# A change to a kernel

A Trainium2 kernel in raw Bass. Each change is traced through the code before it is run; then its result is given, and at the end why.

## The inputs

The reference program's inputs, by name, type and shape:

~~~text
L0_attn_u: float32 [4, 1024, 256]
L0_attn_log_neg_real: float32 [64]
L0_attn_imag: float32 [64]
L0_attn_B_mat: float32 [64, 256]
L0_attn_C_mat: float32 [256, 64]
L0_attn_D: float32 [256]
L0_attn_gamma: float32 [256]
L0_attn_beta: float32 [256]
L0_ffn_gate_w: float32 [64, 256]
L0_ffn_gate_bias: float32 [64]
L0_ffn_eg_w: float32 [64, 128, 256]
L0_ffn_eu_w: float32 [64, 128, 256]
L0_ffn_ed_w: float32 [64, 256, 128]
L0_ffn_sg_w: float32 [256, 256]
L0_ffn_su_w: float32 [256, 256]
L0_ffn_sd_w: float32 [256, 256]
L1_attn_Wq: float32 [256, 1024]
L1_attn_bq: float32 [1024]
L1_attn_Wk: float32 [256, 1024]
L1_attn_bk: float32 [1024]
L1_attn_Wv: float32 [256, 1024]
L1_attn_bv: float32 [1024]
L1_attn_Wo: float32 [1024, 256]
L1_attn_bo: float32 [256]
L1_ffn_w_gate: int32 [768, 256]
L1_ffn_w_up: int32 [768, 256]
L1_ffn_w_down: int32 [256, 768]
~~~

## The kernel

This version passes the check below. Parts that the changes do not touch are left out, as marked.

~~~python
from contextlib import ExitStack
import concourse.bass as bass
from concourse import mybir
ALU = mybir.AluOpType
ACT = mybir.ActivationFunctionType
AX = mybir.AxisListType
F32 = mybir.dt.float32
BF16 = mybir.dt.bfloat16
I32 = mybir.dt.int32
P = 128
BATCH, SEQ, D = 4, 1024, 256
T = BATCH * SEQ
NT = T // P
DC = D // P
NS = 64
E, GROUPS, TOPG, TOPK = 64, 8, 4, 6
EG = E // GROUPS
INTER = 128
NSH = 2
SLOT_BLOCKS = T * TOPK // P + E
SLOTS = SLOT_BLOCKS * P
FILLS, ZERO_ROW = 16, 1024
H, C = 16, 64
HC = H * C
HID = 768
HT = HID // P
EPS = 1e-5
LOG_SEQ = 10
TWO_PI_HI, TWO_PI_MID, TWO_PI_LO = 6.28125, 0.0019350051879882812, 3.019916050561733e-07
ROUND_MAGIC = 12582912.0
INV_TWO_PI = 0.15915494309189535
def view(ap, dims, offset=0):
    return bass.AP(tensor=ap.tensor, offset=ap.offset + offset, ap=[list(ap.ap[0])] + [list(d) for d in dims])
def wait(eng, sem, value):
    if isinstance(value, int) and value <= 0:
        return
    eng.wait_ge(sem, value)
def settle(eng, sem):
    eng.sem_inc(sem, 1)
class Chain:
    def __init__(self, eng, sem):
        self.eng, self.sem, self.n = eng, sem, 0
    def __call__(self, ins):
        self.mark(ins)
        self.join()
    def mark(self, ins):
        self.n += 1
        ins.then_inc(self.sem, 1)
    def join(self):
        self.eng.wait_ge(self.sem, self.n)
class Alloc:
    def __init__(self, nc, ctx, tag):
        self.nc, self.ctx, self.tag = nc, ctx, tag
    def sb(self, name, shape, dt=F32):
        return self.ctx.enter_context(self.nc.sbuf_tensor(f"{self.tag}_{name}", shape, dt))
    def ps(self, name, shape=(P, 512), dt=F32):
        return self.ctx.enter_context(self.nc.psum_tensor(f"{self.tag}_{name}", list(shape), dt))
    def sem(self, name):
        return self.ctx.enter_context(self.nc.semaphore(f"{self.tag}_{name}"))
def tokens(ap):
    return ap.rearrange("(n p) d -> p n d", p=P)
# ... lines 62 to 92 left out
def normalise_and_score(nc, k, io, scratch):
    with ExitStack() as ctx:
# ... lines 95 to 106 left out
        PER = NT // 4
        with nc.Block() as block:
            @block.sync
            def _(sp):
                for q in range(4):
                    sp.dma_start(k.x[:, q * PER:(q + 1) * PER, :],
                                 tokens(io["u"])[:, q * PER:(q + 1) * PER, :]).then_inc(x_in[q], 16)
                sp.dma_start(gate_wT[:], io["gate_wT"].rearrange("(c p) e -> p c e", p=P)).then_inc(w_in, 16)
                sp.dma_start(k.gate_bias[:], io["gate_bias"].partition_broadcast(P)).then_inc(w_in, 16)
                sp.wait_ge(zeroed, 1)
                fill = scratch["slot_x"].rearrange("(q p s) d -> q p (s d)", q=FILLS, p=P)
                for q in range(FILLS):
                    sp.dma_start(fill[q].rearrange("p (r n) -> p r n", n=ZERO_ROW),
                                 view(k.zeros[:], [[0, SLOTS * D // (FILLS * P * ZERO_ROW)], [1, ZERO_ROW]])
                                 ).then_inc(k.slots_filled, 16)
# ... lines 122 to 136 left out
            def _(pool):
                nc.gpsimd.memset(k.zeros[:], 0.0).then_inc(zeroed, 1)
                c = Chain(pool, pool_step)
                pool.wait_ge(moments, NT)
                c(nc.gpsimd.tensor_scalar(rstd[:], mv[:, :, 1], EPS, None, ALU.add))
                nc.gpsimd.tensor_tensor(rstd[:], rstd[:], k.minus_half[:], ALU.pow).then_inc(pow_done, 1)
            @block.tensor
            def _(pe):
                def score(n):
                    pe.wait_ge(evacuated, n + 1)
                    for c in range(DC):
                        ins = nc.tensor.matmul(logits[:, n, :], k.xnT[:, c, n * P:(n + 1) * P], gate_wT[:, c, :],
                                               start=(c == 0), stop=(c == DC - 1), skip_group_check=True)
                    ins.then_inc(logit_done, 1)
# ... lines 151 to 161 left out
            def _(act):
                for n in range(NT):
                    act.wait_ge(turned, n + 1)
                    nc.scalar.copy(k.xnT[:, :, n * P:(n + 1) * P], tr[n % 2][:]).then_inc(evacuated, 1)
                for q in range(4):
                    act.wait_ge(logit_done, NT)
                    nc.scalar.activation(k.score[:, q * 8:(q + 1) * 8, :], logits[:, q * 8:(q + 1) * 8, :],
                                         ACT.Sigmoid).then_inc(score_done, 1)
                act.wait_ge(score_done, 4)
# ... lines 171 to 199 left out
            def _(pool):
                nc.gpsimd.memset(keep[:], 1.0).then_inc(masks, 1)
                nc.gpsimd.memset(keep_t[:], 1.0).then_inc(masks, 1)
                pool.wait_ge(masks, 2)
                nc.gpsimd.memset(view(keep[:], [[E, NT]]), 0.0).then_inc(masks, 1)
                nc.gpsimd.memset(keep_t[:, :, 0], 0.0).then_inc(masks, 1)
# ... lines 206 to 294 left out
def recurrence_and_shared(nc, k, io, scratch):
    with ExitStack() as ctx:
# ... lines 297 to 322 left out
        NW = 11
        HALF = SEQ // 512
        with nc.Block() as block:
            @block.sync
            def _(sp):
                for h in range(2):
                    half = slice(h * NS, (h + 1) * NS)
                    sp.dma_start(vec[half, 0:1], io["log_neg_real"]).then_inc(w_in, 16)
                    sp.dma_start(vec[half, 1:2], io["imag"]).then_inc(w_in, 16)
                    sp.dma_start(cT[half, :], io["cT"]).then_inc(w_in, 16)
                    sp.dma_start(bT[:, :, half], io["bT"].rearrange("(c p) n -> p c n", p=P)).then_inc(w_in, 16)
                for dst, name in ((d1, "D"), (gamma, "gamma"), (beta, "beta")):
                    sp.dma_start(dst[:], io[name].partition_broadcast(P)).then_inc(w_in, 16)
                sp.dma_start(sgT[:], io["sgT"].rearrange("(c p) i -> p c i", p=P)).then_inc(w_in, 16)
                sp.dma_start(suT[:], io["suT"].rearrange("(c p) i -> p c i", p=P)).then_inc(w_in, 16)
                sp.dma_start(sdT[:], io["sdT"].rearrange("(c p) h -> p c h", p=P)).then_inc(w_in, 16)
            W_ALL = 16 * 14
# ... lines 340 to 431 left out
                def shared(q):
                    for i in range(NSH):
                        n = q * NSH + i
                        dve.wait_ge(silu_done, n + 1)
                        wait(dve, sy_done, 4 * (q - 1))
                        v.tensor_tensor(sh[:, q % 2, i, :], sg[:, n % 2, :], ups[:], ALU.mult).then_inc(sh_done, 1)
                def add_shared(n):
                    dve.wait_ge(sy_done, n + 1)
                    dve.wait_ge(pool_step, NT + 1)
                    v.tensor_tensor(k.x[:, n, :], k.x[:, n, :], y[n % 2][:], ALU.add).then_inc(sy_free, 1)
# ... lines 442 to 477 left out
            def _(pe):
                pe.wait_ge(w_in, W_ALL)
                def states_in(b):
                    for h in range(HALF):
                        n = b * HALF + h
                        wait(pe, z_free, n - 1)
                        for c in range(DC):
                            ins = nc.tensor.matmul(z[h][:], bT[:, c, :], k.xnT[:, c, n * 512:(n + 1) * 512],
                                                   start=(c == 0), stop=(c == DC - 1))
                        ins.then_inc(z_done, 1)
# ... lines 488 to 497 left out
                def up(q):
                    for i in range(NSH):
                        n = q * NSH + i
                        wait(pe, sh_done, n)
                        for dst, w in ((ups, suT), (gps, sgT)):
                            for c in range(DC):
                                ins = nc.tensor.matmul(dst[:], w[:, c, i * P:(i + 1) * P],
                                                       k.xnT[:, c, q * 512:(q + 1) * 512],
                                                       start=(c == 0), stop=(c == DC - 1))
                        ins.then_inc(g_done, 1)
                def down(q):
                    pe.wait_ge(sh_done, NSH * (q + 1))
                    for j in range(4):
                        n = 4 * q + j
                        wait(pe, sy_free, n - 1)
                        for i in range(NSH):
                            ins = nc.tensor.matmul(y[n % 2][:], sh[:, q % 2, i, j * P:(j + 1) * P], sdT[:, i, :],
                                                   start=(i == 0), stop=(i == NSH - 1))
                        ins.then_inc(sy_done, 1)
# ... lines 517 to 522 left out
def routed_experts(nc, k, io, scratch):
    RING = 8
    TURNS = SLOT_BLOCKS // RING
    with ExitStack() as ctx:
# ... lines 527 to 541 left out
        pool_settled, sp_settled = a.sem("pool_settled"), a.sem("sp_settled")
        def done(i, j):
            return i * RING + (j + 1)
        def block_loop(eng, blocks):
            blocks(0)
            with eng.Fori(1, TURNS) as i:
                blocks(i)
        with nc.Block() as block:
            @block.gpsimd
            def _(pool):
                def blocks(i):
                    for j in range(RING):
                        b = i * RING + j
                        wait(pool, w_in[j], i * 16)
                        pool.tensor_copy(wi[j][:], k.weight_row[:, bass.ds(b, 1)]).then_inc(idx_ready, 1)
                        pool.wait_ge(idx_ready, done(i, j))
                        wait(pool, y_done, done(i, j) - RING)
                        settle(pool, pool_settled)
                        pool.indirect_dma_start(w[j][:], None, weights,
                                                bass.IndirectOffsetOnAxis(ap=wi[j][:], axis=0)).then_inc(w_in[j], 16)
                block_loop(pool, blocks)
            @block.tensor
            def _(pe):
                def turn(j, i):
                    pe.wait_ge(x_in[j], i * 16 + 16)
                    wait(pe, xT_ready, done(i, j) - 2)
                    for c in range(DC):
                        ins = nc.tensor.transpose(tr[j % 2][:, c, :], xr[j][:, c * P:(c + 1) * P], k.ident[:])
                    ins.then_inc(turned, 1)
                def up(j, i):
                    pe.wait_ge(xT_ready, done(i, j))
                    pe.wait_ge(w_in[j], i * 16 + 16)
                    wait(pe, hid_ready, done(i, j) - 2)
                    for s in range(2):
                        for c in range(DC):
                            ins = nc.tensor.matmul(gu[j % 2][:, s, :], w[j][:, (2 * s + c) * P:(2 * s + c + 1) * P],
                                                   xT[j][:, c, :], start=(c == 0), stop=(c == DC - 1))
                    ins.then_inc(gu_done, 1)
                def down(j, i):
                    pe.wait_ge(hid_ready, done(i, j))
                    wait(pe, y_ready, done(i, j) - 2)
                    nc.tensor.matmul(yp[j % 2][:], hid[j][:], w[j][:, 2 * D:3 * D], start=True,
                                     stop=True).then_inc(y_done, 1)
                def blocks(i):
                    for j in range(RING + 2):
                        if j < RING:
                            turn(j, i)
                        if 1 <= j <= RING:
                            up(j - 1, i)
                        if j >= 2:
                            down(j - 2, i)
                block_loop(pe, blocks)
            @block.scalar
            def _(act):
                def blocks(i):
                    for j in range(RING + 1):
                        if j < RING:
                            act.wait_ge(gu_done, done(i, j))
                            wait(act, hid_ready, done(i, j) - RING)
                            nc.scalar.activation(gate[j][:], gu[j % 2][:, 0, :], ACT.Silu).then_inc(gate_ready, 1)
                        if j >= 1:
                            act.wait_ge(y_done, done(i, j - 1))
                            wait(act, y_out[j - 1], i * 16)
                            nc.scalar.copy(yo[j - 1][:], yp[(j - 1) % 2][:]).then_inc(y_ready, 1)
                block_loop(act, blocks)
            @block.vector
            def _(dve):
                def blocks(i):
                    for j in range(RING + 1):
                        if j < RING:
                            dve.wait_ge(turned, done(i, j))
                            wait(dve, gu_done, done(i, j) - RING)
                            nc.vector.tensor_copy(xT[j][:], tr[j % 2][:]).then_inc(xT_ready, 1)
                        if j >= 1:
                            dve.wait_ge(gate_ready, done(i, j - 1))
                            wait(dve, y_done, done(i, j - 1) - RING)
                            nc.vector.tensor_tensor(hid[j - 1][:], gate[j - 1][:], gu[(j - 1) % 2][:, 1, :],
                                                    ALU.mult).then_inc(hid_ready, 1)
                block_loop(dve, blocks)
            @block.sync
            def _(sp):
                blocks_of = lambda t: scratch[t].rearrange("(b p) d -> p b d", p=P)
                def load(i, j):
                    wait(sp, turned, done(i, j) - RING)
                    settle(sp, sp_settled)
                    sp.dma_start(xr[j][:].unsqueeze(1), blocks_of("slot_x")[:, bass.ds(i * RING + j, 1), :]
                                 ).then_inc(x_in[j], 16)
                def store(i, j):
                    sp.wait_ge(y_ready, done(i, j))
                    settle(sp, sp_settled)
                    sp.dma_start(blocks_of("slot_out")[:, bass.ds(i * RING + j, 1), :], yo[j][:].unsqueeze(1)
                                 ).then_inc(y_out[j], 16)
# ... lines 634 to 643 left out
def combine(nc, k, io, scratch):
    with ExitStack() as ctx:
        a = Alloc(nc, ctx, "cmb")
        RING = 4
# ... lines 648 to 658 left out
            def _(pool):
                for n in range(NT):
                    wait(pool, summed, n - RING + 1)
                    for j in range(TOPK):
                        pool.indirect_dma_start(y[n % RING][:, j, :], None, scratch["slot_out"],
                                                bass.IndirectOffsetOnAxis(ap=k.slot[:, n, j:j + 1], axis=0)
                                                ).then_inc(y_in[n % RING], 16)
                c = Chain(pool, pool_step)
                pool.wait_ge(moments, NT)
                c(nc.gpsimd.tensor_scalar(rstd[:], mv[:, :, 1], EPS, None, ALU.add))
                nc.gpsimd.tensor_tensor(rstd[:], rstd[:], k.minus_half[:], ALU.pow).then_inc(pow_done, 1)
# ... lines 670 to 697 left out
            def _(pe):
                for n in range(NT):
                    pe.wait_ge(xn_done, n + 1)
                    wait(pe, evacuated, n - 1)
                    for c in range(DC):
                        ins = nc.tensor.transpose(tr[n % 2][:, c, :], k.xn[:, n, c * P:(c + 1) * P], k.ident[:])
                    ins.then_inc(turned, 1)
            @block.scalar
            def _(act):
                for n in range(NT):
                    act.wait_ge(turned, n + 1)
                    wait(act, xT_out[n % RING], 16 * (n // RING))
                    nc.scalar.copy(xT[:, n % RING], tr[n % 2][:]).then_inc(evacuated, 1)
# ... lines 711 to 726 left out
HU = H // 2
BLK = 16
NB = C // BLK
FRAME, FRAME_W = (C + 1) * HU, (BLK + 4) * HU
QL = (C + 4) * HU
HALF = C * HU
def plan_chunks():
    out = []
    for a, rows in ((0, 2), (1, 2), (2, 4), (3, 4)):
        for r in range(0, BLK, rows):
            out.append((a, r, rows, C - a * BLK - r))
    return out
CHUNKS = plan_chunks()
NCH = len(CHUNKS)
FIRST = [CHUNKS.index(next(x for x in CHUNKS if x[0] == a)) for a in range(NB)]
def before_in(order, c):
    a, r, rows, n = CHUNKS[c]
    at = order.index(a)
    if at:
        back, held = 0, order[at - 1]
    else:
        back, held = NCH, order[-1]
    step = CHUNKS[FIRST[held]][2]
    return FIRST[held] + (r + rows - 1) // step - back
S_BEFORE = [before_in((3,) if CHUNKS[c][0] == 3 else (0, 1, 2), c) for c in range(NCH)]
PV_BEFORE = [before_in((0, 1, 2, 3), c) for c in range(NCH)]
NPROJ = 6
NUP = HT // 2
NWORK = NPROJ + NUP
LAG = 3
def attention_and_ffn(nc, k, io, scratch):
    with ExitStack() as ctx:
# ... lines 759 to 763 left out
        wgT, wuT, wdT = a.sb("wgT", [P, DC, HID]), a.sb("wuT", [P, DC, HID]), a.sb("wdT", [P, HT, D])
        s_all = a.sb("s", [P, BLK * FRAME + BLK * FRAME_W])
        pv_all = a.sb("pv", [P, BLK * FRAME])
        q = [a.sb(f"q{i}", [P, 2, QL]) for i in range(2)]
        m = [a.sb(f"m{i}", [P, 2, QL]) for i in range(2)]
# ... lines 769 to 777 left out
        out_sb = a.sb("out_sb", [P, D])
        num, den = [a.ps(f"num{i}") for i in range(2)], [a.ps(f"den{i}") for i in range(2)]
        kp, vp = a.ps("kp"), a.ps("vp")
        work, misc = a.ps("work"), a.ps("misc")
        w_in, dequant, x2_in, y_out, padded = (a.sem(s) for s in ("w_in", "dequant", "x2_in", "y_out", "padded"))
        xT_in = [a.sem(f"xT_in{u}") for u in range(2)]
        work_done, work_out, scanned, max_step, kp_ready, vp_ready, mult_done, sub_done, exp_done, pv_done = (
            a.sem(s) for s in ("work_done", "work_out", "scanned", "max_step", "kp", "vp", "mult", "sub", "exp", "pv"))
        num_done, den_done, log_done, inv_ready, newton = (
            a.sem(s) for s in ("num_done", "den_done", "log_done", "inv_ready", "newton"))
        split = a.sem("split")
        silu_done, hid_done, acc_done, y_ready, settled = (
            a.sem(s) for s in ("silu", "hid", "acc", "y_ready", "settled"))
        stage = [s_all[:, i * DC * HID:(i + 1) * DC * HID].bitcast(I32) for i in range(3)]
        rest = s_all[:, 3 * DC * HID:3 * DC * HID + 3 * HC]
        with nc.Block() as block:
            @block.sync
            def _(sp):
                for i, name in enumerate(("WqT", "WkT", "WvT")):
                    sp.dma_start(wqkv[i][:], io[name].rearrange("(c p) n -> p c n", p=P)).then_inc(w_in, 16)
                for i, name in enumerate(("bq", "bk", "bv")):
                    sp.dma_start(rest[:, i * HC:(i + 1) * HC], io[name].partition_broadcast(P)).then_inc(w_in, 16)
                sp.dma_start(wo[:], io["Wo"].rearrange("(c p) n -> p c n", p=P)).then_inc(w_in, 16)
                for i, (name, c) in enumerate((("wgT", DC), ("wuT", DC), ("wdT", HT))):
                    sp.dma_start(stage[i].rearrange("p (c n) -> p c n", c=c),
                                 io[name].rearrange("(c p) n -> p c n", p=P)).then_inc(w_in, 16)
            @block.gpsimd
            def _(pool):
                for t in (q[0], q[1], m[0], m[1]):
                    nc.gpsimd.memset(t[:], 0.0).then_inc(padded, 1)
                nc.gpsimd.memset(pv_all[:], 0.0).then_inc(padded, 1)
                pool.wait_ge(padded, 5)
            @block.vector
            def _(dve):
                dve.wait_ge(w_in, 160)
                v = nc.vector
                for i, w in enumerate((wgT, wuT, wdT)):
                    v.tensor_scalar(w[:].rearrange("p c n -> p (c n)"), stage[i], 1.0 / 127.0, None,
                                    ALU.mult).then_inc(dequant, 1)
                parts = bias[:].rearrange("p w n -> p (w n)")
                c = Chain(dve, split)
                c.mark(v.memset(keep_max[:], 0.0))
                c.mark(v.memset(keep_min[:], 0.0))
                c.mark(v.memset(part_rows[:], 0.0))
                c(v.tensor_copy(parts, rest))
                c.mark(v.memset(keep_max[:, :, 0], -3.0e38))
                c.mark(v.memset(keep_min[:, :, 0], 3.0e38))
                for row in (0, 64, 96):
                    c.mark(v.memset(part_rows[row:row + 1, :], 1.0))
                c(v.tensor_tensor(rest, rest, parts, ALU.subtract))
                c(v.tensor_copy(parts[64:128, :], rest[64:128, :]))
                c(v.tensor_tensor(rest[64:128, :], rest[64:128, :], parts[64:128, :], ALU.subtract))
                c(v.tensor_copy(parts[96:128, :], rest[96:128, :]))
                dve.wait_ge(dequant, 3)
                c(v.memset(s_all[:], 0.0))
        def unit_loop(eng, unit):
            for t in range(2):
                for h in range(2):
                    unit(t, t, h)
            with eng.Fori(1, NT // 2) as i:
                for u in range(2):
                    for h in range(2):
                        unit(i * 2 + u, u, h)
        def first(t):
            return isinstance(t, int) and t == 0
        def count(t, h, c):
            return t * (2 * NCH) + (h * NCH + c + 1)
        def work_use(t, at):
            if isinstance(t, int) and t < 0:
                return at + 1
            return t * NWORK + (NPROJ + at + 1)
        def s_row(x):
            return (x % BLK) * FRAME if x < 3 * BLK else BLK * FRAME + (x % BLK) * FRAME_W
        def s_part(c):
            a, r, rows, n = CHUNKS[c]
            width = FRAME if a < 3 else FRAME_W
            return view(s_all[:], [[width + HU, rows], [1, n * HU]], s_row(a * BLK + r) + r * HU)
        def pv_part(c):
            a, r, rows, n = CHUNKS[c]
            return view(pv_all[:], [[FRAME + HU, rows], [1, n * HU]], r * FRAME + r * HU)
        def by_query(x, h, c):
            a, r, rows, n = CHUNKS[c]
            return view(x, [[HU, rows], [1, n * HU]], h * QL + (a * BLK + r) * HU)
        def by_key(x, c):
            a, r, rows, n = CHUNKS[c]
            return view(x, [[0, rows], [1, n * HU]])
        PE_WORK = {0: {0: (0,), 4: (1,)}, 1: {0: (2,), 3: (3,), 6: (4,), 9: (5,), 12: (6,), 15: (7,), 18: (8,)}}
        ACT_WORK = {0: {3: (0,), 7: (1,)}, 1: {3: (2,), 6: (3,), 9: (4,), 12: (5,), 15: (6,), 18: (7,), 21: (8,)}}
        PE_DOWN = 12
        DVE_SCAN, DVE_MAX, DVE_DIVIDE, DVE_OUT = {6: 0, 9: 1}, 20, 7, 20
        POOL_MAX, POOL_HID = 12, 4
        ACT_V, ACT_SUMS, ACT_K = 1, 4, 21
        with nc.Block() as block:
            @block.sync
            def _(sp):
                def load(t, u):
                    if not isinstance(t, int) or t >= 2:
                        sp.wait_ge(work_done, work_use(t - 2, NWORK - 1))
                        settle(sp, settled)
                    sp.dma_start(xT[u][:].rearrange("p c t -> p (c t)"),
                                 scratch["xT"][bass.ds(t, 1)].rearrange("o p n -> (o p) n")).then_inc(xT_in[u], 16)
                def finish(t):
                    wait(sp, y_ready, t)
                    settle(sp, settled)
                    sp.dma_start(x2[:], tokens(scratch["x2"])[:, bass.ds(t, 1), :].rearrange("p o d -> p (o d)")
                                 ).then_inc(x2_in, 16)
                    sp.wait_ge(y_ready, t + 1)
                    settle(sp, settled)
                    sp.dma_start(tokens(io["out"])[:, bass.ds(t, 1), :].rearrange("p o d -> p (o d)"), out_sb[:]
                                 ).then_inc(y_out, 16)
                def unit(t, u, h):
                    if h == 0:
                        load(t + 1, 1 - u)
                        if not first(t):
                            finish(t - 1)
                load(0, 0)
                unit_loop(sp, unit)
                finish(NT - 1)
                sp.wait_ge(y_out, 16 * NT)
            @block.gpsimd
            def _(pool):
                def maxima(t, u):
                    pool.wait_ge(scanned, t * 4 + 4)
                    turned = [[HALF, 2], [1, C], [C, HU]]
                    nc.gpsimd.tensor_tensor(view(m[u][:], [[QL, 2], [HU, C], [1, HU]]), view(k_top[:], turned),
                                            view(q[u][:], [[QL, 2], [HU, C], [1, HU]]), ALU.mult).then_inc(max_step, 1)
                    nc.gpsimd.tensor_tensor(view(low_q[:], [[HALF, 2], [HU, C], [1, HU]]), view(k_low[:], turned),
                                            view(q[u][:], [[QL, 2], [HU, C], [1, HU]]), ALU.mult).then_inc(max_step, 1)
                def gated(t):
                    pool.wait_ge(silu_done, t + 1)
                    nc.gpsimd.tensor_tensor(hid[:], hid[:], gu_sb[:, :, 1], ALU.mult).then_inc(hid_done, 1)
                def unit(t, u, h):
                    if h == 0:
                        pool.wait_ge(max_step, t * 3 + 3)
                    for c in range(NCH):
                        pool.wait_ge(mult_done, count(t, h, c))
                        nc.gpsimd.tensor_tensor(s_part(c), s_part(c), by_query(m[u][:], h, c), ALU.subtract
                                                ).then_inc(sub_done, 1)
                        if c == POOL_HID and h == 0 and not first(t):
                            gated(t - 1)
                        if c == POOL_MAX and h == 1:
                            maxima(t + 1, 1 - u)
                maxima(0, 0)
                unit_loop(pool, unit)
                gated(NT - 1)
            @block.scalar
            def _(act):
                def copy_k(t, h):
                    act.wait_ge(work_out, work_use(t - 1, 3))
                    wait(act, mult_done, count(t, h, -1))
                    nc.scalar.copy(kp[:], kk[:, h, :]).then_inc(kp_ready, 1)
                def copy_v(t, h):
                    act.wait_ge(work_out, work_use(t - 1, 5))
                    wait(act, pv_done, count(t, h, -1))
                    nc.scalar.copy(vp[:], vv[:, h, :]).then_inc(vp_ready, 1)
                def reciprocal(t, h):
                    n = t * 2 + h
                    act.wait_ge(den_done, count(t, h, NCH - 1))
                    wait(act, newton, n * 3)
                    nc.scalar.activation(log_den[:], den[h][:], ACT.Ln).then_inc(log_done, 1)
                    act.wait_ge(log_done, n + 1)
                    nc.scalar.activation(inv[:], log_den[:], ACT.Exp, scale=-1.0).then_inc(inv_ready, 1)
                def evacuate(t, u, at):
                    n = work_use(t - 1, at)
                    act.wait_ge(work_done, n)
                    half = at % 2
                    if at < 2:
                        wait(act, mult_done, count(t - 1, 0, -1))
                        nc.scalar.copy(q[u][:, half, 0:HALF], work[:]).then_inc(work_out, 1)
                    elif at < 4:
                        wait(act, kp_ready, t * 2)
                        wait(act, max_step, t * 3)
                        nc.scalar.copy(view(k_low[:], [[C, HU], [1, C]], half * HALF),
                                       view(work[:], [[1, HU], [HU, C]]))
                        nc.scalar.copy(kk[:, half, :], work[:]).then_inc(work_out, 1)
                    else:
                        wait(act, vp_ready, t * 2)
                        nc.scalar.copy(vv[:, half, :], work[:]).then_inc(work_out, 1)
                def keep_up(t, r):
                    act.wait_ge(work_done, work_use(t, NPROJ + r))
                    wait(act, hid_done, t)
                    nc.scalar.copy(gu_sb[:, r].rearrange("p s h t -> p (s h t)"), work[:]).then_inc(work_out, 1)
                def unit(t, u, h):
                    before = (t, 0) if h else (t - 1, 1)
                    for c in range(NCH):
                        act.wait_ge(sub_done, count(t, h, c))
                        nc.scalar.activation(s_part(c), s_part(c), ACT.Exp, scale=C ** -0.5).then_inc(exp_done, 1)
                        if c == ACT_V:
                            copy_v(t, h)
                        if c == ACT_K:
                            copy_k(*((t, 1) if h == 0 else (t + 1, 0)))
                        if c == ACT_SUMS and not (first(t) and h == 0):
                            reciprocal(*before)
                        for at in ACT_WORK[h].get(c, ()):
                            if at < NPROJ:
                                evacuate(t + 1, 1 - u, at)
                            else:
                                keep_up(t, at - NPROJ)
                    if h == 1:
                        act.wait_ge(work_out, work_use(t, NWORK - 1))
                        wait(act, acc_done, t)
                        nc.scalar.activation(hid[:], gu_sb[:, :, 0], ACT.Silu).then_inc(silu_done, 1)
                for at in range(NPROJ):
                    evacuate(0, 0, at)
                copy_k(0, 0)
                unit_loop(act, unit)
                reciprocal(NT - 1, 1)
            @block.vector
            def _(dve):
                v = nc.vector
                def products(t, u, h, c):
                    dve.wait_ge(kp_ready, t * 2 + h + 1)
                    wait(dve, den_done, count(t, h, S_BEFORE[c]))
                    v.tensor_tensor(s_part(c), by_query(q[u][:], h, c), by_key(kp[:], c), ALU.mult
                                    ).then_inc(mult_done, 1)
                def times_v(t, h, c):
                    dve.wait_ge(exp_done, count(t, h, c))
                    dve.wait_ge(vp_ready, t * 2 + h + 1)
                    wait(dve, num_done, count(t, h, PV_BEFORE[c]))
                    v.tensor_tensor(pv_part(c), s_part(c), by_key(vp[:], c), ALU.mult).then_inc(pv_done, 1)
                def scans(t, half):
                    flat = lambda x: x[:].rearrange("p h c -> p (h c)")
                    wait(dve, max_step, t * 3)
                    dve.wait_ge(work_out, work_use(t - 1, 2 + half))
                    v.tensor_tensor_scan(k_top[:, half, :], flat(keep_max), k_low[:, half, :], 0.0, ALU.add, ALU.max
                                         ).then_inc(scanned, 1)
                    dve.wait_ge(scanned, t * 4 + (2 * half + 1))
                    v.tensor_tensor_scan(k_low[:, half, :], flat(keep_min), k_low[:, half, :], 0.0, ALU.add, ALU.min
                                         ).then_inc(scanned, 1)
                def larger(t, u):
                    dve.wait_ge(max_step, t * 3 + 2)
                    v.tensor_tensor(m[u][:, :, 0:HALF], m[u][:, :, 0:HALF], low_q[:], ALU.max).then_inc(max_step, 1)
                def divide(t, h):
                    n = t * 6 + 3 * h
                    dve.wait_ge(inv_ready, t * 2 + h + 1)
                    v.tensor_tensor(den[h][:], den[h][:], inv[:], ALU.mult).then_inc(newton, 1)
                    dve.wait_ge(newton, n + 1)
                    v.scalar_tensor_tensor(out=inv2[:], in0=den[h][:], scalar=2.0, in1=inv[:],
                                           op0=ALU.subtract, op1=ALU.mult).then_inc(newton, 1)
                    dve.wait_ge(newton, n + 2)
                    if h == 0:
                        wait(dve, acc_done, t)
                    v.scalar_tensor_tensor(out=attnT[:, NB * h:NB * h + NB, :].rearrange("p c t -> p (c t)"),
                                           in0=num[h][:], scalar=-1.0, in1=inv2[:], op0=ALU.mult, op1=ALU.mult
                                           ).then_inc(newton, 1)
                def output(t):
                    dve.wait_ge(acc_done, t + 1)
                    dve.wait_ge(x2_in, 16 * (t + 1))
                    wait(dve, y_out, 16 * t)
                    v.tensor_tensor(out_sb[:], misc[:, 0:D], x2[:], ALU.add).then_inc(y_ready, 1)
                def unit(t, u, h):
                    before = (t, 0) if h else (t - 1, 1)
                    started = not (first(t) and h == 0)
                    for s in range(NCH):
                        products(t, u, h, s)
                        if s >= LAG:
                            times_v(t, h, s - LAG)
                        elif started:
                            times_v(*before, NCH + s - LAG)
                        if s in DVE_SCAN and h == 1:
                            scans(t + 1, DVE_SCAN[s])
                        if s == DVE_MAX and h == 1:
                            larger(t + 1, 1 - u)
                        if s == DVE_DIVIDE and started:
                            divide(*before)
                        if s == DVE_OUT and h == 0 and not first(t):
                            output(t - 1)
                scans(0, 0)
                scans(0, 1)
                larger(0, 0)
                unit_loop(dve, unit)
                for c in range(NCH - LAG, NCH):
                    times_v(NT - 1, 1, c)
                divide(NT - 1, 1)
                output(NT - 1)
            @block.tensor
            def _(pe):
                def project(t, u, at):
                    pe.wait_ge(xT_in[u], 8 * (t - u) + 16)
                    wait(pe, work_out, work_use(t - 1, at - 1))
                    which, half = at // 2, at % 2
                    for c in range(DC):
                        nc.tensor.matmul(work[:], xT[u][:, c, :], wqkv[which][:, c, half * 512:half * 512 + 512],
                                         start=(c == 0), stop=False)
                    nc.tensor.matmul(work[:], part_rows[:], bias[:, which, half * 512:half * 512 + 512],
                                     start=False, stop=True).then_inc(work_done, 1)
                def up(t, u, r):
                    pe.wait_ge(work_out, work_use(t, NPROJ + r - 1))
                    for s, w in enumerate((wgT, wuT)):
                        for h in range(2):
                            tile = 2 * r + h
                            for c in range(DC):
                                ins = nc.tensor.matmul(work[:, (2 * s + h) * P:(2 * s + h + 1) * P],
                                                       w[:, c, tile * P:(tile + 1) * P], xT[u][:, c, :],
                                                       start=(c == 0), stop=(c == DC - 1))
                    ins.then_inc(work_done, 1)
                def sums(t, h, c):
                    pe.wait_ge(pv_done, count(t, h, c))
                    a, r0, rows, n = CHUNKS[c]
                    for dst, buf, done in ((num[h], pv_all, num_done), (den[h], s_all, den_done)):
                        for x in range(a * BLK + r0, a * BLK + r0 + rows):
                            row = (x % BLK) * FRAME if buf is pv_all else s_row(x)
                            for b in range(a, NB):
                                ins = nc.tensor.matmul(dst[:, b * P:(b + 1) * P],
                                                       buf[:, row + (b - a) * P:row + (b - a + 1) * P], k.ident[:],
                                                       start=(x == 0 and b == 0), stop=False, is_transpose=True,
                                                       skip_group_check=True)
                        ins.then_inc(done, 1)
                def down(t):
                    pe.wait_ge(newton, t * 6 + 6)
                    pe.wait_ge(hid_done, t + 1)
                    wait(pe, y_ready, t)
                    for c in range(HC // P):
                        nc.tensor.matmul(misc[:, 0:D], attnT[:, c, :], wo[:, c, :], start=(c == 0), stop=False)
                    for i in range(HT):
                        ins = nc.tensor.matmul(misc[:, 0:D], hid[:, i // 2, i % 2, :], wdT[:, i, :], start=False,
                                               stop=(i == HT - 1))
                    ins.then_inc(acc_done, 1)
                def unit(t, u, h):
                    for c in range(NCH):
                        if c == 0:
                            wait(pe, newton, t * 6 + (3 * h - 3))
                        sums(t, h, c)
                        for at in PE_WORK[h].get(c, ()):
                            if at < NPROJ:
                                project(t + 1, 1 - u, at)
                            else:
                                up(t, u, at - NPROJ)
                        if c == PE_DOWN and h == 0 and not first(t):
                            down(t - 1)
                for at in range(NPROJ):
                    project(0, 0, at)
                unit_loop(pe, unit)
                down(NT - 1)
class Shared:
    pass
def build(nc, io, scratch):
    k = Shared()
    with ExitStack() as outer:
        a = Alloc(nc, outer, "k")
        make_constants(nc, a, k)
        with ExitStack() as early:
            b = Alloc(nc, early, "e")
            k.x, k.xn = b.sb("x", [P, NT, D]), b.sb("xn", [P, NT, D])
            k.slot = b.sb("slot", [P, NT, 8], I32)
            k.choice_w = b.sb("choice_w", [P, TOPK, NT])
            k.weight_row = b.sb("weight_row", [P, SLOT_BLOCKS], I32)
            k.slots_filled = b.sem("slots_filled")
            with ExitStack() as turned:
                c = Alloc(nc, turned, "t")
                k.zeros = c.sb("zeros", [P, ZERO_ROW])
                k.xnT = c.sb("xnT", [P, DC, T])
                k.score, k.gate_bias = c.sb("score", [P, NT, E]), c.sb("gate_bias", [P, E])
                normalise_and_score(nc, k, io, scratch)
                route(nc, k, io, scratch)
                recurrence_and_shared(nc, k, io, scratch)
            routed_experts(nc, k, io, scratch)
            combine(nc, k, io, scratch)
        attention_and_ffn(nc, k, io, scratch)
def kernel(**inputs):
    import numpy as np
    import concourse.bacc as bacc
    from concourse.bass_utils import run_bass_kernel_spmd
    g = {n: np.asarray(v) for n, v in inputs.items()}
    f0, f1, s0, a1 = "L0_ffn_", "L1_ffn_", "L0_attn_", "L1_attn_"
    def halves(w):
        return w.reshape(E, INTER, DC, P).transpose(0, 3, 2, 1).reshape(E * P, DC * INTER)
    def by_channel(w):
        return w.reshape(-1, 2, H // 2, C).transpose(0, 1, 3, 2).reshape(w.shape)
    arrays = {
        "u": g[s0 + "u"].reshape(T, D),
        "log_neg_real": g[s0 + "log_neg_real"].reshape(NS, 1), "imag": g[s0 + "imag"].reshape(NS, 1),
        "bT": g[s0 + "B_mat"].T, "cT": g[s0 + "C_mat"].T,
        "D": g[s0 + "D"], "gamma": g[s0 + "gamma"], "beta": g[s0 + "beta"],
        "gate_wT": g[f0 + "gate_w"].T, "gate_bias": g[f0 + "gate_bias"],
        "experts": np.concatenate([halves(g[f0 + "eg_w"]), halves(g[f0 + "eu_w"]),
                                   g[f0 + "ed_w"].transpose(0, 2, 1).reshape(E * P, D)], axis=1),
        "sgT": g[f0 + "sg_w"].T, "suT": g[f0 + "su_w"].T, "sdT": g[f0 + "sd_w"].T,
        "WqT": by_channel(g[a1 + "Wq"]), "WkT": by_channel(g[a1 + "Wk"]), "WvT": by_channel(g[a1 + "Wv"]),
        "Wo": by_channel(g[a1 + "Wo"].T).T,
        "bq": by_channel(g[a1 + "bq"]), "bk": by_channel(g[a1 + "bk"]), "bv": by_channel(g[a1 + "bv"]),
        "bo": g[a1 + "bo"],
        "wgT": g[f1 + "w_gate"].T, "wuT": g[f1 + "w_up"].T, "wdT": g[f1 + "w_down"].T,
    }
    arrays = {n: np.ascontiguousarray(v) for n, v in arrays.items()}
    nc = bacc.Bacc("TRN2", target_bir_lowering=False, num_devices=1)
    io = {n: nc.dram_tensor(n, v.shape, mybir.dt.from_np(v.dtype), kind="ExternalInput").ap()
          for n, v in arrays.items()}
    io["out"] = nc.dram_tensor("out", (T, D), F32, kind="ExternalOutput").ap()
    scratch = {n: nc.dram_tensor(n, shape, F32).ap() for n, shape in (
        ("slot_x", (SLOTS, D)), ("slot_out", (SLOTS, D)), ("x2", (T, D)),
        ("xT", (NT + 1, P, D)))}
    build(nc, io, scratch)
    r = run_bass_kernel_spmd(nc, [arrays], core_ids=[0])
    return r.results[0]["out"].reshape(BATCH, SEQ, D)
~~~

## The check

Each version is built for the chip and then run in the instruction-level simulator with its race detector on. The run must end, and the outputs must be finite and agree with the reference within bounds. A version can fail by a data race, a semaphore race, a deadlock, NaN or inf, wrong values, a read of memory that it has not written, or a refusal by the build. The simulator fills memory that was never written with NaN and refuses most reads of bytes that still belong to an earlier tile. The race detector takes semaphore waits and drains, with what follows from them, as order. Queue order serves between TensorE's matmuls and transposes, except in the row-tile case below; on another engine it does not order a compute instruction's write after an earlier compute instruction's read, whatever the distance. It also counts as data races, when nothing orders them, two engines on one PSUM bank and 32-partition quadrant, reads included; two matmuls from different row tiles of one tiling mode into one bank and quadrant; and two Pool instructions in which different Q7 cores both read or both write the same 16 partitions, the cores being counted from each operand's start partition. A wait on an engine's compute instruction covers its earlier compute instructions. Most reads of SBUF or PSUM bytes last written under another tensor's name are refused, padding included.

## Change 1, to the kernel above

~~~diff
--- before.py
+++ after.py
@@ -988,6 +988,7 @@
                 def products(t, u, h, c):
                     dve.wait_ge(kp_ready, t * 2 + h + 1)
                     wait(dve, den_done, count(t, h, S_BEFORE[c]))
+                    wait(dve, pv_done, count(t, h, S_BEFORE[c]))
                     v.tensor_tensor(s_part(c), by_query(q[u][:], h, c), by_key(kp[:], c), ALU.mult
                                     ).then_inc(mult_done, 1)
                 def times_v(t, h, c):
@@ -1015,6 +1016,7 @@
                     v.scalar_tensor_tensor(out=inv2[:], in0=den[h][:], scalar=2.0, in1=inv[:],
                                            op0=ALU.subtract, op1=ALU.mult).then_inc(newton, 1)
                     dve.wait_ge(newton, n + 2)
+                    dve.wait_ge(num_done, count(t, h, NCH - 1))
                     if h == 0:
                         wait(dve, acc_done, t)
                     v.scalar_tensor_tensor(out=attnT[:, NB * h:NB * h + NB, :].rearrange("p c t -> p (c t)"),
@@ -1072,9 +1074,10 @@
                                                        start=(c == 0), stop=(c == DC - 1))
                     ins.then_inc(work_done, 1)
                 def sums(t, h, c):
-                    pe.wait_ge(pv_done, count(t, h, c))
                     a, r0, rows, n = CHUNKS[c]
-                    for dst, buf, done in ((num[h], pv_all, num_done), (den[h], s_all, den_done)):
+                    for dst, buf, ready, done in ((den[h], s_all, exp_done, den_done),
+                                                  (num[h], pv_all, pv_done, num_done)):
+                        pe.wait_ge(ready, count(t, h, c))
                         for x in range(a * BLK + r0, a * BLK + r0 + rows):
                             row = (x % BLK) * FRAME if buf is pv_all else s_row(x)
                             for b in range(a, NB):
~~~

### Trace

1. Hunks in order.
 - `products`: adds `wait(dve, pv_done, count(t, h, S_BEFORE[c]))` before the write of `s_part(c)`.
 - `divide`: adds `dve.wait_ge(num_done, count(t, h, NCH - 1))` before the read of `num[h]`.
 - `sums`: drops the leading `pv_done` wait. The `den[h]` transposes from `s_all` now come first, behind `exp_done`; the `num[h]` transposes from `pv_all` follow, behind `pv_done`. No shape, bank or allocation changes.

2. Index tables. `CHUNKS` has 8+8+4+4 = 24 entries and `FIRST` = [0, 8, 16, 20]. `S_BEFORE` is -8,-8,-7,-7,-6,-6,-5,-5 for c = 0..7 (16+(r+1)//4-24, checked at c=0 and c=7). It is 0..7 for c = 8..15, then 9, 11, 13, 15 for 16..19 and -4..-1 for 20..23. `PV_BEFORE` starts -4 (c=0), ends a=0 at -1, then 0..7, then 9, 11, 13, 15, then 16..19.

3. Does DVE wait in `products` on a `times_v` it has not yet issued? At step s, `products(s)` precedes `times_v(s-3)`, so chunks up to s-4 are issued. c=8 needs 0 and has 4. c=16 needs 9 and has 12. c=19 needs 15 and has exactly 15, from step 18. c=0 of a later unit needs index -8, and the previous unit issued up to 20, which is -4. c=20 needs -4, long issued. In the very first unit, count(0,0,-8) = -7 is skipped by `wait`; count(0,1,-8) = 17 is chunk 16 of the first unit. No self-wait forms.

4. What did `den_done` used to imply? PE reached it after `pv_done`, so it covered the DVE read of `s_part` in `times_v`. Now den(c) can finish while `times_v(c)` still reads those rows, and DVE queue order does not order a later write after that read. The added `pv_done` wait uses the same index as the `den_done` wait, hence the same old rows, and `pv_done` rises only in `times_v`. Both readers are covered; the Pool and ACT accesses are covered by den_done → exp_done → sub_done.

5. Does den(c) read only finished bytes after `exp_done` c? For row x it reads from `s_row(x)` for (NB-a)*128 columns. `s_part(c)` covers each of its rows from the diagonal to that end, plus an overhang inside the frame: (64+1)*8 = 520 = FRAME for a=0, and 128+24 = 152 of 160 for a=3. The columns before the diagonal hold the zeros of `v.memset(s_all[:], 0.0)`. The in-place Exp covers the whole part and increments `exp_done` once per chunk, in order, so count(t,h,c) is exact. DVE reading the same SBUF rows meanwhile is read against read.

6. Does anything read `num[h]` too early? ACT `reciprocal` waits `den_done` 23 and touches only `den[h]`, `log_den` and `inv`. `inv_ready` no longer implies that num is complete. The final op of `divide` reads `num[h]`, and `num_done` at count(t,h,23) stands just before it. The first two ops use `den[h]` and `inv`, ordered by den_done through `inv_ready`.

7. Overwriting the banks: at c == 0 PE waits newton t*6+3h-3, which is the third increment of `divide(t-1,h)`. That follows both the den write and the num read. `num` and `den` are separate full-bank tensors, so swapping their order leaves each one's `start=(x == 0 and b == 0)` clear alone in its bank.

8. `pv_all`: `times_v` waits `num_done` at `PV_BEFORE`; num(c) still follows `pv_done` c, and its increment stays on num's last transpose. `vp` is guarded in `copy_v` by `pv_done`, untouched.

9. Can the new order lock? PE runs den(c), num(c), den(c+1). num(c) needs `times_v(c)`, issued after `products(c+3)`. For c=16 that is `products(19)`, needing den_done and pv_done 15, both before num(16). `times_v(23)` falls at step 2 of the next unit, ahead of `divide` at step 7, so its wait for num_done 23 is met by PE without that divide: the PE newton wait at c=0 of the unit between concerns the other h. After the loop, `times_v` 21..23 precede `divide(NT-1,1)`. ACT at c=4 waits den_done 23, which arrives no later than before. No cycle closes.

10. Semaphores: no new increment appears; each of exp_done, pv_done, num_done and den_done has one incrementing engine.

11. The riskiest access is `products` overwriting `s_part` under `times_v`, closed by `wait(dve, pv_done, count(t, h, S_BEFORE[c]))`; next is the `num[h]` read, closed by the `num_done` wait. The left-out lines do not bear on this loop. The forecast is a pass.

Verdict before the run: it passes the check (chance of passing: 94 in 100).

### Result

The version passed the check. It also gave the right result on a Trainium2 chip.

## Why change 1 passed

A near version failed with a data race:

~~~text
PsumBankConflict: PSUM bank conflict (core 0): DVE READ(at_num1) and the earlier PE WRITE(at_num1) both use PSUM bank 1, partitions 0-31, and nothing orders them: the earlier instruction is PE instruction #24445 and engine DVE is only synchronized with PE instructions through #24441.
Prior Instruction I-11862 :  PE Matmult out=[dt.float32@at_num1_set+384:[[512, 128], [1, 128]]] in=[dt.float32@k_ident_set:[[128, 128], [1, 128]], dt.float32@at_pv_set+7800:[[8320, 128], [1, 128]]] start_tensor_calc=False stop_tensor_calc=False is_transpose=True tile_size=(128, 128) tile_position=(0, 0)  update:S[at_num_done]++1
[cut]
~~~

From that version to this one:

~~~diff
--- before.py
+++ after.py
@@ -1017,4 +1017,5 @@
                                            op0=ALU.subtract, op1=ALU.mult).then_inc(newton, 1)
                     dve.wait_ge(newton, n + 2)
+                    dve.wait_ge(num_done, count(t, h, NCH - 1))
                     if h == 0:
                         wait(dve, acc_done, t)
~~~

Running den before num breaks an implied order. Before, ACT's wait on `den_done` covered num too, because den came last on PE. Now `den_done` for chunk 23 rises while its `num[h]` transposes can still be running, and DVE reaches `divide` through `inv_ready`. Inside the loop ACT has by then also waited, at `c == 3`, on the `work_done` of a projection that PE issues after those transposes, so `inv_ready` still covers num there. After the loop `reciprocal(NT - 1, 1)` has no such wait before it, and its `inv_ready` reaches no further on PE than the last den transpose. The line that keeps it right is `dve.wait_ge(num_done, count(t, h, NCH - 1))`, ahead of the final op that reads `in0=num[h][:]`.

The near version lacks only that line. Its message names a DVE read of `at_num1` against PE #24445, with DVE synchronized only through #24441. The PE write reads `at_pv` from 7800 = 15 × 520 into `at_num1` from 384: row 63, b = 3, the last num transpose of chunk 23, which carries `at_num_done`. Chunk 23 has four den and four num transposes, so #24441 is the last den one. The DVE instruction is not printed, but the only DVE read of `num[h]` in the printed code is the third op of `divide`; the call left open is `divide(NT - 1, 1)`.

The deciding rule, that two engines on one PSUM bank and quadrant need an order, comes from the check and the message; the Trainium skill's PSUM page calls such a collision a hardware error.

A version without the `pv_done` wait in `products` is not run.

The trace in hindsight. The forecast was right. Step 6 decided it: it saw that `inv_ready` no longer implies a complete num, and closed the read with the `num_done` wait; the near version's race is exactly that read. Step 6 is too broad where it says that `inv_ready` no longer implies a complete num: inside the loop ACT's `work_done` wait at `c == 3` still implies it, and only `divide(NT - 1, 1)` is open; the added wait is needed all the same.

Recounted: the `S_BEFORE` and `PV_BEFORE` values, the margin in step 3 (`products(19)` needs chunk 15, issued at step 18), and step 7's newton value t*6+3h-3, the third increment of `divide(t-1,h)`.

The pass settles step 9's deadlock doubt. It also agrees with step 4's claim that the added `pv_done` wait replaces the cover `den_done` lost, though no run shows the version without it. No step rested on left-out lines.

To carry over. When two result streams that shared one readiness wait are reordered or split, list every consumer that waited only on the stream formerly finished last, and check that waits or drains still order each after the other stream's accesses to the bank it reads or the source it overwrites.
